# A change to a kernel

A Trainium2 kernel in Tile for eight cores. Each change is traced through the code before it is run; then its result is given, and at the end why.

## The inputs

From the reference program:

~~~python
kernel_name = 'mk_seq_preln_d1_jaxref_r8_780300'
~~~

The reference program's inputs, by name, type and shape, before any split over the cores:

~~~text
L0_attn_x: bfloat16 [1, 1024, 256]
L0_attn_W_q: bfloat16 [256, 256]
L0_attn_W_kv: bfloat16 [256, 256]
L0_attn_W_o: bfloat16 [256, 256]
L0_ffn_ln1_w: bfloat16 [256]
L0_ffn_ln2_w: bfloat16 [256]
L0_ffn_Wq: bfloat16 [256, 256]
L0_ffn_Wk: bfloat16 [256, 256]
L0_ffn_Wv: bfloat16 [256, 256]
L0_ffn_Wo: bfloat16 [256, 256]
L0_ffn_A: bfloat16 [256, 16]
L0_ffn_B: bfloat16 [16, 1024]
L0_ffn_W_in_base: bfloat16 [1024, 256]
L0_ffn_W_up_base: bfloat16 [1024, 256]
L0_ffn_W_down: bfloat16 [256, 1024]
~~~

## The kernel

This version passes the check below.

~~~python
import numpy as np
import ml_dtypes
from concourse import mybir
import concourse.bass as bass
from concourse.replica_groups import CoreAddress, get_dma_mask_from_physical, logical_to_physical_core_id
AF = mybir.ActivationFunctionType
AL = mybir.AluOpType
AX = mybir.AxisListType
BF = mybir.dt.bfloat16
F32 = mybir.dt.float32
EN = mybir.EngineType
NEG = -1.0e30
ONES2 = 1.0019378662109375
ALL8 = ("core_a", "core_b", "hbm")
def input_shard_spec():
    return {"L0_attn_x": (None, ALL8, None)}
def _constants():
    j = np.arange(8)
    d = np.arange(16)
    c = np.cos(2 * np.pi * np.outer(d, j) / 16)
    s = np.sin(2 * np.pi * np.outer(d, j) / 16)
    alt = (-1.0) ** d
    dre, dim = c / 4.0, -s / 4.0
    dim[:, 0] = alt / 4.0
    ga1, ga2, gb = c / 8.0, -c / 8.0, -s / 8.0
    ga1[:, 0] = 1.0 / 16
    ga2[:, 0] = alt / 16
    gb[:, 0] = 0.0
    e8 = np.eye(8)
    dft = np.concatenate([np.kron(e8, dre), np.kron(e8, dim)], 1)
    inv = np.concatenate([np.kron(e8, ga1), np.kron(e8, ga2), np.kron(e8, gb)], 1)
    w = np.array([1.0] + [2.0] * 7)
    ss = np.kron(np.eye(16), np.outer(w, np.ones(8)))
    ident = np.eye(128)
    i = np.arange(128)
    mask = np.where(i[None, :] <= i[:, None], 0.0, NEG)
    def halves(m):
        h = m.reshape(2, 64, 128).transpose(1, 0, 2).reshape(64, 256)
        return np.concatenate([h, h], 0)
    idh, mkh = halves(ident), halves(mask)
    for p in (63, 127):
        idh[p, 128:192], idh[p, 192:256] = 1.0, 0.0
        mkh[p, 192:256] = NEG
    bdm = (i[:, None] // 16 == np.arange(8)[None, :]).astype(float)
    crit = np.concatenate([dft, ident, ss], 1)
    rest = np.concatenate([inv, idh, mkh, bdm], 1)
    cen = np.concatenate([np.eye(256) - 1.0 / 256, np.full((256, 1), 1.0 / 256)], 1)
    sgn = np.concatenate([np.full((256,), -1.0), [1.0]])
    cen = np.concatenate([cen[:128], cen[128:], np.broadcast_to(sgn, (128, 257))], 1)
    before = (np.arange(8)[None, :] < np.arange(8)[:, None]).astype(np.float32)
    before = np.ascontiguousarray(np.broadcast_to(before[:, None, :], (8, 128, 8)))
    return crit.astype(ml_dtypes.bfloat16), rest.astype(ml_dtypes.bfloat16), cen.astype(ml_dtypes.bfloat16), before
def kernel(tc, ins, outs):
    nc = tc.nc
    out = outs[0]
    crit_np, rest_np, cen_np, before_np = _constants()
    crit_d = nc.inline_tensor(crit_np, name="c_crit")
    rest_d = nc.inline_tensor(rest_np, name="c_rest")
    cen_d = nc.inline_tensor(cen_np, name="c_cen")
    before_d = nc.inline_tensor(before_np, name="c_before")
    groups = [list(range(8))]
    mm = nc.tensor.matmul
    with tc.sbuf_pool(name="sb", bufs=1) as sb, tc.psum_pool(name="ps", bufs=1) as ps:
        uid = [0]
        def psum(tag, shape, dt=F32):
            uid[0] += 1
            return ps.tile(shape, dt, name=f"{tag}{uid[0]}", tag=tag, bufs={"nat": 2, "st": 3, "o": 1}[tag])
        def act(o, i, func, **kw):
            nc.scalar.activation(out=o, in_=i, func=func, **kw)
        def evac(eng, o, i):
            if eng == "a":
                act(o, i, AF.Copy)
            else:
                nc.vector.tensor_copy(out=o, in_=i)
        def sbt(name, shape, dt=BF):
            return sb.tile(shape, dt, name=name)
        x_sb = sbt("x_sb", [128, 256])
        crit = sbt("crit", [128, 384])
        rest = sbt("rest", [128, 712])
        cen = sbt("cen", [128, 771])
        wq1 = sbt("wq1", [128, 2, 256])
        wkv1 = sbt("wkv1", [128, 2, 256])
        wo1 = sbt("wo1", [128, 2, 256])
        before = sbt("before", [128, 8], F32)
        lnw = sbt("lnw", [128, 4])
        lnf = sbt("lnf", [128, 4], F32)
        wqk = sbt("wqk", [128, 4, 256])
        wv = sbt("wv", [128, 2, 256])
        woa = sbt("woa", [128, 2, 256])
        amat = sbt("amat", [128, 2, 16])
        bmat = sbt("bmat", [16, 1024])
        win = sbt("win", [128, 8, 256])
        wup = sbt("wup", [128, 8, 256])
        wdn = sbt("wdn", [128, 2, 1024])
        tot_all = sbt("tot_all", [128, 8, 2], F32)
        qk = sbt("qk", [128, 2, 8, 128])
        vall = sbt("vall", [128, 8, 34])
        mod_all = sbt("mod_all", [128, 8, 16])
        out_all = sbt("out_all", [128, 8, 256])
        wz = sbt("wz", [128, 128])
        eps = sbt("eps", [128, 2], F32)
        ones = sbt("ones", [128, 128], F32)
        mxt = [sbt(f"mxt{i}", [128, 3, 128]) for i in range(3)]
        dft, ident, ssw = crit[:, 0:128], crit[:, 128:256], crit[:, 256:384]
        inv = rest[:, 0:192]
        idh = rest[:, 192:448].rearrange("p (a b) -> p a b", a=2)
        mkh = rest[:, 448:704].rearrange("p (a b) -> p a b", a=2)
        bdm = rest[:, 704:712]
        order = tc.manual_schedule(engines={EN.PE, EN.Activation, EN.DVE, EN.Pool, EN.SP})
        coll = tc.collective(
            replica_groups=groups,
            shared_outs=[tot_all[:], qk[:], vall[:], mod_all[:], out_all[:]],
            sems=7,
        )
        with order:
            nc.scalar.preload_act_table_set("natural_log_exp_and_others")
            nc.sync.dma_start(out=x_sb[:], in_=ins["L0_attn_x"][0, :, :])
            nc.sync.dma_start(out=crit[:], in_=crit_d[:, :])
            nc.sync.dma_start(out=wkv1[:], in_=ins["L0_attn_W_kv"][:, :].rearrange("(b p) i -> p b i", p=128))
            nc.sync.dma_start(out=wq1[:], in_=ins["L0_attn_W_q"][:, :].rearrange("(b p) i -> p b i", p=128))
            nc.sync.dma_start(out=wo1[:], in_=ins["L0_attn_W_o"][:, :].rearrange("(b p) i -> p b i", p=128))
            nc.sync.dma_start(out=cen[:], in_=cen_d[:, :])
            nc.sync.dma_start(out=rest[:], in_=rest_d[:, :])
            nc.vector.memset(wz[:].bitcast(F32), 0.0)
            nc.vector.memset(eps[:, 0:1], 1e-5)
            nc.vector.memset(eps[:, 1:2], 1e-11)
            nc.vector.memset(qk[:, 0].rearrange("p a b -> p (a b)").bitcast(F32), 0.0)
            nc.gpsimd.memset(qk[:, 1].rearrange("p a b -> p (a b)").bitcast(F32), ONES2)
            nc.gpsimd.memset(vall[:].rearrange("p a b -> p (a b)").bitcast(F32), ONES2)
            for t in mxt:
                nc.gpsimd.memset(t[:].rearrange("p a b -> p (a b)").bitcast(F32), 0.0)
            nc.vector.memset(ones[:], 1.0)
            for n, key in enumerate(("L0_ffn_Wq", "L0_ffn_Wk")):
                nc.sync.dma_start(out=wqk[:, 2 * n:2 * n + 2, :], in_=ins[key][:, :].rearrange("(b p) i -> p b i", p=128))
            nc.sync.dma_start(out=wv[:], in_=ins["L0_ffn_Wv"][:, :].rearrange("(b p) i -> p b i", p=128))
            nc.sync.dma_start(out=woa[:], in_=ins["L0_ffn_Wo"][:, :].rearrange("(b p) i -> p b i", p=128))
            pid = nc.sync.partition_id()
            nc.sync.dma_start(out=before[:], in_=before_d[bass.ds(pid, 1), :, :].rearrange("a p r -> (a p) r"))
            nc.gpsimd.dma_start(out=amat[:], in_=ins["L0_ffn_A"][:, :].rearrange("(b p) i -> p b i", p=128))
            with nc.allow_non_contiguous_dma(reason="small strided parameter loads"):
                nc.gpsimd.dma_start(out=lnw[:, 0:2], in_=ins["L0_ffn_ln1_w"][:].rearrange("(b p) -> p b", p=128))
                nc.gpsimd.dma_start(out=lnw[:, 2:4], in_=ins["L0_ffn_ln2_w"][:].rearrange("(b p) -> p b", p=128))
            nc.gpsimd.tensor_copy(out=lnf[:], in_=lnw[:])
            nc.gpsimd.dma_start(out=bmat[:], in_=ins["L0_ffn_B"][:, :])
        with coll as cc, tc.manual_schedule(engines={EN.PE, EN.Activation, EN.DVE, EN.Pool, EN.SP}):
            st6 = sbt("st6", [128, 6], F32)
            mv = sbt("mv", [128, 2], F32)
            rs = sbt("rs", [128, 1], F32)
            xl = sbt("xl", [128, 256])
            nc.vector.bn_stats(out=st6[:], in_=x_sb[:])
            nc.vector.bn_aggr(out=mv[:], in_=st6[:])
            act(rs[:], mv[:, 1:2], AF.Ln, bias=eps[:, 0:1])
            act(rs[:], rs[:], AF.Exp, scale=-0.5)
            nc.vector.tensor_scalar(out=xl[:], in0=x_sb[:], scalar1=mv[:, 0:1], scalar2=rs[:], op0=AL.subtract, op1=AL.mult)
            dmean = sbt("dmean", [128, 2, 128])
            nc.gpsimd.tensor_scalar(out=dmean[:, 0], in0=ident, scalar1=mv[:, 0:1], scalar2=None, op0=AL.mult)
            dm32 = sbt("dm32", [128, 128], F32)
            nc.gpsimd.tensor_scalar(out=dm32[:], in0=ident, scalar1=mv[:, 0:1], scalar2=None, op0=AL.mult)
            nc.gpsimd.tensor_tensor(out=dmean[:, 1], in0=dm32[:], in1=dmean[:, 0], op=AL.subtract)
            wf = sbt("wf", [128, 2, 2, 2, 128])
            xt = sbt("xt", [128, 2, 128])
            ob = psum("o", [128, 512])
            def warm(n, dst=None):
                d = psum("st", [128, 128])[:] if dst is None else dst
                for _ in range(n):
                    mm(d, lhsT=wz[:], rhs=wz[:], start=True, stop=True)
            def fold(n, w):
                for ib in range(2):
                    p = psum("st", [128, 2, 128])
                    for o in range(2):
                        mm(p[:, :, 64 * o:64 * o + 64], lhsT=w[:, o, ib * 128:(ib + 1) * 128],
                           rhs=dft.rearrange("p (c f) -> p c f", c=2), start=True, stop=True)
                    evac("ad"[ib], wf[:, n, ib], p[:])
            def spectra(n):
                p = psum("nat", [128, 2, 128])[:]
                for c in range(2):
                    for ib in range(2):
                        mm(p[:, c, :], lhsT=wf[:, n, ib, c, :], rhs=xt[:, ib, :], start=ib == 0, stop=ib == 1)
                sq = sbt(f"sq{n}", [128, 2, 128])
                act(sq[:], p, AF.Square)
                return p, sq
            def norms(n, sq):
                s_p = psum("st", [128, 128])
                for c in range(2):
                    mm(s_p[:], lhsT=ssw, rhs=sq[:, c], start=c == 0, stop=c == 1)
                r = sbt(f"rn{n}", [128, 128], F32)
                act(r[:], s_p[:], AF.Ln)
                act(r[:], r[:], AF.Exp, scale=-0.5)
                return r
            warm(22)
            fold(0, wkv1)
            xt_p = psum("nat", [128, 2, 128], BF)
            for b in range(2):
                nc.tensor.transpose(xt_p[:, b, :], xl[:, b * 128:(b + 1) * 128], ident)
            nc.vector.tensor_copy(out=xt[:], in_=xt_p[:])
            fold(1, wq1)
            spk, sqk = spectra(0)
            spq, sqq = spectra(1)
            rk = norms(0, sqk)
            wot = sbt("wot", [128, 2, 257])
            for vb in range(2):
                p = psum("st", [128, 257])
                for o in range(2):
                    mm(p[:], lhsT=wo1[:, o, vb * 128:(vb + 1) * 128], rhs=cen[:, 257 * o:257 * o + 257], start=o == 0, stop=o == 1)
                nc.vector.tensor_copy(out=wot[:, vb], in_=p[:])
            wof = sbt("wof", [128, 3, 257])
            def wofold(m):
                p = psum("st", [128, 257])
                for vb in range(2):
                    mm(p[64 * vb:64 * vb + 64, :], lhsT=inv[:, 64 * m:64 * m + 64], rhs=wot[:, vb, :], start=True, stop=True)
                return p
            rq = norms(1, sqq)
            kn = sbt("kn", [128, 2, 128], F32)
            tot = sbt("tot", [128, 2], F32)
            for c in range(2):
                nc.vector.tensor_tensor_reduce(out=kn[:, c, :], in0=spk[:, c, :], in1=rk[:], scale=1.0, scalar=0.0,
                                               op0=AL.mult, op1=AL.add, accum_out=tot[:, c:c + 1])
            cc.remote_dma_broadcast_einops(tot_all[:], tot[:], remote_sem=cc.sems[0], repeat="R p c -> S p R c")
            cc.wait_inc(cc.sems[0], 16, acquire=[tot_all[:]])
            nc.vector.memset(win[0:1, 0, 0:1], 0.0)
            src = ins["L0_ffn_W_in_base"][:, :].rearrange("(b p) i -> p b i", p=128)
            for h in range(4):
                nc.sync.dma_start(out=win[:, 2 * h:2 * h + 2, :], in_=src[:, 2 * h:2 * h + 2, :])
            src = ins["L0_ffn_W_up_base"][:, :].rearrange("(b p) i -> p b i", p=128)
            for h in range(4):
                nc.sync.dma_start(out=wup[:, 2 * h:2 * h + 2, :], in_=src[:, 2 * h:2 * h + 2, :])
            src = ins["L0_ffn_W_down"][:, :].rearrange("(b p) i -> p b i", p=128)
            for b in range(2):
                for h in range(2):
                    nc.sync.dma_start(out=wdn[:, b, 512 * h:512 * h + 512], in_=src[:, b, 512 * h:512 * h + 512])
            w0 = wofold(0)
            act(wof[:, 0], w0[:], AF.Copy)
            w1 = wofold(1)
            act(wof[:, 1], w1[:], AF.Copy)
            w2 = wofold(2)
            act(wof[:, 2], w2[:], AF.Copy)
            x1_p = ob[:, 0:257]
            for z in range(2):
                mm(x1_p, lhsT=dmean[:, z], rhs=cen[:, 514:771], start=z == 0, stop=False)
            mm(x1_p[:, 0:256], lhsT=ident, rhs=x_sb[:], start=False, stop=False)
            qn = sbt("qn", [128, 2, 128], F32)
            kc = sbt("kc", [128, 2, 128], F32)
            nc.vector.tensor_tensor(out=qn[:], in0=spq, in1=rq[:, None, :].to_broadcast([128, 2, 128]), op=AL.mult)
            for c in range(2):
                nc.vector.tensor_tensor_scan(out=kc[:, c, :], data0=ones[:], data1=kn[:, c, :], initial=0.0, op0=AL.mult, op1=AL.add)
            wqkt = sbt("wqkt", [128, 2, 2, 2, 128])
            for n in range(2):
                tp = psum("st", [128, 2, 256], BF)
                for ib in range(2):
                    for vb in range(2):
                        nc.tensor.transpose(tp[:, ib, vb * 128:(vb + 1) * 128], wqk[:, 2 * n + vb, ib * 128:(ib + 1) * 128], ident)
                for ib in range(2):
                    evac("a", wqkt[:, n, ib].rearrange("p b (s d) -> p b s d", s=8), tp[:, ib].rearrange("p (s b d) -> p b s d", s=8, b=2))
            wint = sbt("wint", [128, 2, 1024])
            wupt = sbt("wupt", [128, 2, 1024])
            wdnt = sbt("wdnt", [128, 8, 256])
            def wtr(dst, src, ib, hf, eng):
                tp = psum("st", [128, 4, 128], BF)
                for f in range(4):
                    nc.tensor.transpose(tp[:, f, :], src[:, 4 * hf + f, ib * 128:(ib + 1) * 128], ident)
                evac(eng, dst[:, ib, 512 * hf:512 * hf + 512].rearrange("p (f c) -> p f c", f=4), tp[:])
            def wtd(q, eng):
                tp = psum("nat", [128, 4, 256], BF)
                for f in range(4):
                    for o in range(2):
                        fb = 4 * q + f
                        nc.tensor.transpose(tp[:, f, o * 128:(o + 1) * 128], wdn[:, o, fb * 128:(fb + 1) * 128], ident)
                evac(eng, wdnt[:, 4 * q:4 * q + 4, :], tp[:])
            pm = sbt("pm", [128, 2, 8], F32)
            pref = sbt("pref", [128, 2], F32)
            for c in range(2):
                nc.vector.tensor_tensor_reduce(out=pm[:, c, :], in0=tot_all[:, :, c], in1=before[:], scale=1.0, scalar=0.0,
                                               op0=AL.mult, op1=AL.add, accum_out=pref[:, c:c + 1])
            pr = sbt("pr", [128, 2, 2, 128])
            for c in range(2):
                nc.vector.scalar_tensor_tensor(out=pr[:, c], in0=kc[:, c:c + 1, :].to_broadcast([128, 2, 128]), scalar=pref[:, c:c + 1],
                                               in1=qn[:], op0=AL.add, op1=AL.mult)
            terms = [(0, 0, 0), (0, 1, 2), (1, 0, 2), (1, 1, 1)]
            for n, (kcix, qix, m) in enumerate(terms):
                mm(x1_p, lhsT=pr[:, kcix, qix, :], rhs=wof[:, m, :], start=False, stop=n == 3)
            rs2 = sbt("rs2", [128, 3], F32)
            junk = sbt("junk", [128, 256])
            act(junk[:], x1_p[:, 0:256], AF.Square, accum_out=rs2[:, 2:3])
            act(rs2[:, 0:1], rs2[:, 2:3], AF.Ln, scale=(1.0 + 1e-6) / 256, bias=eps[:, 1:2])
            act(rs2[:, 0:1], rs2[:, 0:1], AF.Exp, scale=-0.5)
            wtr(wint, win, 0, 0, "d")
            m_p = psum("st", [128, 2, 16])
            for vb in range(2):
                for o in range(2):
                    mm(m_p[:, vb, :], lhsT=woa[:, o, vb * 128:(vb + 1) * 128], rhs=amat[:, o, :], start=o == 0, stop=o == 1)
            m_sb = sbt("m_sb", [128, 2, 16])
            nc.vector.tensor_copy(out=m_sb[:], in_=m_p[:])
            bd = sbt("bd", [128, 2, 8, 16])
            for vb in range(2):
                nc.gpsimd.tensor_tensor(out=bd[:, vb], in0=m_sb[:, vb:vb + 1, :].to_broadcast([128, 8, 16]),
                                        in1=bdm[:, :, None].to_broadcast([128, 8, 16]), op=AL.mult)
            wtr(wint, win, 0, 1, "d")
            u = sbt("u", [128, 256])
            ut1 = sbt("ut1", [128, 2, 128])
            ut2 = sbt("ut2", [128, 2, 128])
            ut_p = []
            for b in range(2):
                sl = slice(b * 128, (b + 1) * 128)
                nc.vector.tensor_scalar(out=u[:, sl], in0=x1_p[:, sl], scalar1=rs2[:, 0:1], scalar2=None, op0=AL.mult)
                ut_p.append(psum("st", [128, 128], BF))
                nc.tensor.transpose(ut_p[b][:], u[:, sl], ident)
            for b in range(2):
                nc.vector.tensor_scalar(out=ut1[:, b], in0=ut_p[b][:], scalar1=lnf[:, b:b + 1], scalar2=None, op0=AL.mult)
            wvt_p = psum("st", [128, 2, 256])
            for ib in range(2):
                for vb in range(2):
                    mm(wvt_p[:, ib, vb * 128:(vb + 1) * 128], lhsT=wv[:, vb, ib * 128:(ib + 1) * 128],
                       rhs=bd[:, vb].rearrange("p h c -> p (h c)"), start=True, stop=True)
            wvt = sbt("wvt", [128, 2, 256])
            qk_s = [sbt(f"qk_s{b}", [128, 2, 128]) for b in range(2)]
            qk_p = [psum("nat", [128, 2, 128]) for b in range(2)]
            for ib in range(2):
                for b in range(2):
                    for n in range(2):
                        mm(qk_p[b][:, n, :], lhsT=wqkt[:, n, ib, b, :], rhs=ut1[:, ib, :], start=ib == 0 and n == 0, stop=ib == 1 and n == 1)
            for b in range(2):
                evac("da"[b], qk_s[b][:], qk_p[b][:])
            act(wvt[:], wvt_p[:], AF.Copy)
            for b in range(2):
                nc.vector.tensor_scalar(out=ut2[:, b], in0=ut_p[b][:], scalar1=lnf[:, 2 + b:3 + b], scalar2=None, op0=AL.mult)
            wtr(wint, win, 1, 0, "d")
            wtr(wint, win, 1, 1, "d")
            wtr(wupt, wup, 1, 1, "d")
            v_p = psum("st", [128, 256])
            for ib in range(2):
                mm(v_p[:], lhsT=ut1[:, ib, :], rhs=wvt[:, ib, :], start=ib == 0, stop=ib == 1)
            v_s = sbt("v_s", [128, 256])
            act(v_s[:], v_p[:], AF.Copy)
            for b in range(2):
                cc.remote_dma_broadcast_einops(qk[64 * b:64 * b + 16], qk_s[b][:], remote_sem=cc.sems[1], rearrange="R (S d) g t -> S d g R t")
            cc.remote_dma_broadcast_einops(vall[:, :, 1:33], v_s[:], remote_sem=cc.sems[2], rearrange="R t (S f) -> S t R f")
            cc.wait_inc(cc.sems[1], 32, acquire=[qk[:]])
            cc.wait_inc(cc.sems[2], 16, acquire=[vall[:]])
            act(rs2[:, 1:2], rs2[:, 2:3], AF.Ln, scale=1.0 / 256, bias=eps[:, 0:1])
            act(rs2[:, 1:2], rs2[:, 1:2], AF.Exp, scale=-0.5)
            r1 = sbt("r1", [128, 2], F32)
            nc.gpsimd.tensor_scalar(out=r1[:, 0:1], in0=rs2[:, 1:2], scalar1=1.0, scalar2=None, op0=AL.add)
            nc.vector.tensor_copy(out=r1[:, 1:2], in_=x1_p[:, 256:257])
            res = sbt("res", [128, 256], F32)
            wtr(wupt, wup, 0, 1, "d")
            act(res[:], x1_p[:, 0:256], AF.Identity, scale=r1[:, 0:1], bias=r1[:, 1:2])
            units = ((0, 1), (7,), (6,), (5,), (4,), (3,), (2,))
            blocks = [[(j, qt, kt) for j, qt in enumerate(un) for kt in range(qt + 1)] for un in units]
            o_f = ob[:, 0:272].rearrange("p (q c) -> p q c", q=8)
            pt = [sbt(f"pt{i}", [128, 2, 8, 128]) for i in range(3)]
            qm = [sbt(f"qm{i}", [128, 3, 128]) for i in range(3)]
            pts, qms = {}, {}
            od = ob[:, 384:512]
            def rows(h):
                return slice(64 * h, 64 * h + 64)
            def diag(p, r, c, natural):
                ops = []
                for z in range(2):
                    k = slice(64 * z, 64 * z + 64)
                    w, x = (idh[r, z, :], mkh[r, z, k]) if natural else (mkh[r, z, :], idh[r, z, k])
                    ops.append((64, lambda z=z, w=w, x=x: mm(p[:, c + 64 * z:c + 64 * z + 64], lhsT=w, rhs=x, start=False, stop=z == 1)))
                return ops
            def fill(i, h, p):
                r = rows(h)
                ops, red, c = [], [], 0
                for j, qt in enumerate(units[i]):
                    nk, base, k = qt + 1, c, 0
                    while k < nk:
                        n = min(nk - k, 4 - (c // 128) % 4)
                        ops.append((128 * n, lambda c=c, n=n, k=k, qt=qt, nk=nk: mm(
                            p[:, c:c + 128 * n], lhsT=qk[r, 0, qt, :], rhs=qk[r, 1, k:k + n, :], start=True, stop=k + n != nk)))
                        c += 128 * n
                        k += n
                    ops += diag(p, r, c - 128, True)
                    red.append((j, base, c))
                return ops, red
            def NAT(i, h):
                p = psum("nat", [128, 1024])
                ops, red = fill(i, h, p)
                def reduce():
                    for j, c0, c1 in red:
                        nc.vector.tensor_reduce(out=mxt[i % 3][:, j, 32 + 64 * h:33 + 64 * h], in_=p[:, c0:c1], axis=AX.X, op=AL.max, negate=True)
                return ops + [(0, reduce)]
            def NAT2(i):
                p = psum("nat", [128, 2, 512])
                a, red = fill(i, 0, p[:, 0])
                b, _ = fill(i, 1, p[:, 1])
                zipped(a, b)
                for j, c0, c1 in red:
                    nc.vector.tensor_reduce(out=mxt[i % 3][:, j, 32:128:64], in_=p[:, :, c0:c1], axis=AX.X, op=AL.max, negate=True)
            def MT(i):
                p = od.rearrange("p (a b) -> p a b", a=1) if len(units[i]) == 1 else psum("st", [128, 4, 128])
                for j, qt in enumerate(units[i]):
                    mm(p[:, j], lhsT=mxt[i % 3][:, j, :], rhs=ident, start=True, stop=False)
                    mm(p[:, j], lhsT=ident, rhs=qk[:, 0, qt, :], start=False, stop=True)
                n = len(units[i])
                qms[i] = (qm[i % 3][:, 0:n], p[:, 0:n])
            def EV(i, eng="a"):
                evac(eng, *qms[i])
            def ST(i, h, half=None):
                if half is None:
                    return ST(i, h, 0) + ST(i, h, 1)
                bl = blocks[i][4 * half:4 * half + 4]
                if not bl:
                    return []
                p = psum("st", [128, 512])
                pts[i, h, half] = (p[:].rearrange("p (s q) -> p s q", s=4), len(bl))
                return scores(i, h, bl, p)
            def scores(i, h, bl, p):
                r = rows(h)
                ops = []
                for s, (j, qt, kt) in enumerate(bl):
                    ops.append((128, lambda s=s, j=j, qt=qt, kt=kt: mm(p[:, 128 * s:128 * s + 128], lhsT=qk[r, 1, kt, :], rhs=qm[i % 3][r, j, :], start=True, stop=kt != qt)))
                    if kt == qt:
                        ops += diag(p, r, 128 * s, False)
                return ops
            def ST2(i):
                p = psum("nat", [128, 2, 4, 128])
                q = p[:].rearrange("p h s q -> p h (s q)")
                zipped(scores(i, 0, blocks[i], q[:, 0]), scores(i, 1, blocks[i], q[:, 1]))
                n = len(blocks[i])
                act(pt[i % 3][:, :, 0:n, :], p[:, :, 0:n], AF.Exp, scale=0.25)
            def EXP(i, h, half):
                if (i, h, half) in pts:
                    p, n = pts[i, h, half]
                    act(pt[i % 3][:, h, 4 * half:4 * half + n, :], p[:, 0:n], AF.Exp, scale=0.25)
            def zipped(*lists):
                ops, t = [list(x) for x in lists], [0] * len(lists)
                while any(ops):
                    n = min((k for k in range(len(ops)) if ops[k]), key=lambda k: t[k])
                    w, op = ops[n].pop(0)
                    t[n] += w
                    op()
            def PV(i, h):
                for s, (j, qt, kt) in enumerate(blocks[i]):
                    mm(last[:, 17 * h:17 * h + 17] if qt == 2 else o_f[:, qt - (qt > 2), 17 * h:17 * h + 17], lhsT=pt[i % 3][:, h, s, :], rhs=vall[:, kt, 17 * h:17 * h + 17],
                       start=kt == 0, stop=kt == qt)
            run = zipped
            ups = sbt("ups", [128, 8, 128])
            def proj(d, w, hf, stop):
                for fb in range(4):
                    for ib in range(2):
                        c = 512 * hf + 128 * fb
                        mm(d[:, fb, :], lhsT=w[:, ib, c:c + 128], rhs=ut2[:, ib, :],
                           start=fb == 0 and ib == 0, stop=stop and fb == 3 and ib == 1)
            def UP(hf, eng):
                d = psum("st", [128, 4, 128])
                proj(d, wupt, hf, True)
                evac(eng, ups[:, 4 * hf:4 * hf + 4], d[:])
            gate = []
            def GATE(hf):
                gate.append(psum("st", [128, 4, 128]))
                proj(gate[hf], wint, hf, False)
            rl = sbt("rl", [128, 8, 2], F32)
            on = sbt("on", [128, 8, 2, 16], F32)
            md = sbt("md", [128, 8, 16])
            def norm(o, q0, q1, parts):
                nc.vector.reciprocal(out=rl[:, q0:q1], in_=o[:, :, 0:34:33])
                nc.vector.tensor_tensor(out=on[:, q0:q1], in0=o[:, :, 1:33].rearrange("p q (h c) -> p q h c", h=2),
                                        in1=rl[:, q0:q1, :, None].to_broadcast([128, q1 - q0, 2, 16]), op=AL.mult)
                for d, p0, p1 in parts:
                    nc.vector.tensor_tensor(out=md[:, d:d + p1 - p0], in0=on[:, p0:p1, 0], in1=on[:, p0:p1, 1], op=AL.add)
            NAT2(0)
            run(NAT(1, 0))
            wtr(wupt, wup, 0, 0, "a")
            MT(0)
            EV(0)
            run(NAT(1, 1))
            zipped(ST(0, 1), ST(0, 0))
            EXP(0, 1, 0)
            EXP(0, 0, 0)
            run(NAT(2, 0))
            MT(1)
            EV(1)
            run(NAT(2, 1))
            wtr(wupt, wup, 1, 0, "a")
            for i in (1, 2):
                n, t = NAT(i + 2, 0), ST(i, 1)
                if i == 1:
                    run(t[:4])
                    t = t[4:]
                zipped(n, t)
                EXP(i, 1, 0)
                EXP(i, 1, 1)
                if i == 1:
                    PV(0, 1)
                    PV(0, 0)
                if i > 1:
                    PV(i - 1, 0)
                MT(i + 1)
                EV(i + 1)
                zipped(NAT(i + 2, 1), ST(i, 0))
                EXP(i, 0, 0)
                EXP(i, 0, 1)
                PV(i, 1)
            NAT2(5)
            zipped(ST(3, 1), ST(3, 0, 0))
            EXP(3, 1, 0)
            EXP(3, 1, 1)
            PV(2, 0)
            MT(4)
            EV(4)
            NAT2(6)
            EXP(3, 0, 0)
            run(ST(3, 0, 1))
            EXP(3, 0, 1)
            PV(3, 1)
            MT(5)
            EV(5)
            zipped(ST(4, 1, 0), ST(4, 0, 0))
            EXP(4, 1, 0)
            EXP(4, 0, 0)
            PV(3, 0)
            wtd(0, "d")
            MT(6)
            EV(6, "d")
            zipped(ST(4, 1, 1), ST(4, 0, 1))
            EXP(4, 1, 1)
            EXP(4, 0, 1)
            ST2(5)
            UP(0, "d")
            ST2(6)
            PV(4, 1)
            PV(4, 0)
            PV(5, 1)
            PV(5, 0)
            norm(o_f[:, 0:7], 0, 7, ((0, 0, 2), (3, 2, 7)))
            last = psum("st", [128, 34])
            GATE(0)
            PV(6, 1)
            PV(6, 0)
            norm(last[:, None, :], 7, 8, ((2, 7, 8),))
            nc.scalar.preload_act_table_set("silu_and_others")
            cc.remote_dma_broadcast_einops(mod_all[:], md[:], remote_sem=cc.sems[3], rearrange="R p S c -> S p R c")
            cc.wait_inc(cc.sems[3], 16, acquire=[mod_all[:]])
            GATE(1)
            ha_p = psum("nat", [16, 128])
            for ib in range(2):
                mm(ha_p[:], lhsT=amat[:, ib, :], rhs=ut2[:, ib, :], start=ib == 0, stop=ib == 1)
            hat = sbt("hat", [16, 128], F32)
            nc.vector.tensor_scalar(out=hat[:], in0=ha_p[:], scalar1=0.1, scalar2=None, op0=AL.mult)
            UP(1, "a")
            wtd(1, "d")
            mod_p = psum("nat", [16, 2, 512])
            for r in range(8):
                for z in range(2):
                    k = slice(64 * z, 64 * z + 64)
                    mm(mod_p[:, z, 0:64], lhsT=mod_all[k, r, :], rhs=ident[k, k], start=r == 0, stop=r == 7)
            th = sbt("th", [16, 2, 64], F32)
            act(th[:], mod_p[:, :, 0:64], AF.Tanh)
            warm(6, od)
            m2 = sbt("m2", [16, 128])
            nc.vector.tensor_tensor(out=m2[:], in0=th[:].rearrange("p a b -> p (a b)"), in1=hat[:], op=AL.mult)
            gs = sbt("gs", [128, 8, 128])
            gu = sbt("gu", [128, 8, 128])
            y_p = ob[:, 0:256]
            for fb in range(8):
                mm(gate[fb // 4][:, fb % 4, :], lhsT=bmat[:, fb * 128:(fb + 1) * 128], rhs=m2[:], start=False, stop=fb % 4 == 3)
            warm(8, od)
            for k in range(4):
                sl = slice(2 * k, 2 * k + 2)
                act(gs[:, sl], gate[k // 2][:, 2 * (k % 2):2 * (k % 2) + 2], AF.Silu)
                nc.vector.tensor_tensor(out=gu[:, sl], in0=gs[:, sl], in1=ups[:, sl], op=AL.mult)
                for fb in range(2 * k, 2 * k + 2):
                    mm(y_p, lhsT=gu[:, fb, :], rhs=wdnt[:, fb, :], start=fb == 0, stop=fb == 7)
            y = sbt("y", [128, 256])
            nc.vector.tensor_tensor(out=y[:], in0=y_p, in1=res[:], op=AL.add)
            parts = ((1, 3), (3, 6), (6, 8))
            for arm in tc.SwitchCoreId([EN.Pool, EN.SP]):
                rank = arm.logical % 8
                me = logical_to_physical_core_id(arm.logical, arm.node_id_4)
                root = logical_to_physical_core_id(arm.logical - rank, arm.node_id_4)
                dst = CoreAddress.from_physical(root)
                mask = get_dma_mask_from_physical(me, root)
                if rank == 0:
                    rows8 = out[0, :, :].rearrange("(r p) f -> p r f", r=8, p=128)
                    nc.sync.dma_start(out=rows8[:, 0, :], in_=y[:])
                    for n, (r0, r1) in enumerate(parts):
                        total = 0
                        for r in range(r0, r1):
                            src = logical_to_physical_core_id(arm.logical + r, arm.node_id_4)
                            total += bin(get_dma_mask_from_physical(src, root)).count("1")
                        cc.wait_inc(cc.sems[4 + n], total, acquire=[out_all[:, r0:r1, :]])
                        nc.sync.dma_start(out=rows8[:, r0:r1, :], in_=out_all[:, r0:r1, :])
                else:
                    part = next(n for n, (r0, r1) in enumerate(parts) if r0 <= rank < r1)
                    cc.remote_dma(out_all[:, rank, :], y[:], remote_sem=cc.sems[4 + part], pid=dst.pnc, routing_id=dst.rid, dma_engine_mask=mask)
~~~

## The check

Each version is built for the chip and then run in the instruction-level simulator with its race detector on. The run must end, and the outputs must be finite and agree with the reference within bounds. A version can fail by a data race, a semaphore race, a deadlock, NaN or inf, wrong values, a read of memory that it has not written, or a refusal by the build. The simulator fills memory that was never written with NaN and refuses most reads of bytes that still belong to an earlier tile. Tile gives a tile its slot at its first write; tiles of one tag take their slots in the order in which the code first writes them, while other ready work may be reordered; a deadlock over slots is found when the kernel is built.

## Change 1, to the kernel above

~~~diff
--- before.py
+++ after.py
@@ -140,8 +140,6 @@
             with nc.allow_non_contiguous_dma(reason="small strided parameter loads"):
                 nc.gpsimd.dma_start(out=lnw[:, 0:2], in_=ins["L0_ffn_ln1_w"][:].rearrange("(b p) -> p b", p=128))
                 nc.gpsimd.dma_start(out=lnw[:, 2:4], in_=ins["L0_ffn_ln2_w"][:].rearrange("(b p) -> p b", p=128))
-            nc.gpsimd.tensor_copy(out=lnf[:], in_=lnw[:])
-            nc.gpsimd.dma_start(out=bmat[:], in_=ins["L0_ffn_B"][:, :])
         with coll as cc, tc.manual_schedule(engines={EN.PE, EN.Activation, EN.DVE, EN.Pool, EN.SP}):
             st6 = sbt("st6", [128, 6], F32)
             mv = sbt("mv", [128, 2], F32)
@@ -196,13 +194,15 @@
             fold(1, wq1)
             spk, sqk = spectra(0)
             spq, sqq = spectra(1)
-            rk = norms(0, sqk)
             wot = sbt("wot", [128, 2, 257])
-            for vb in range(2):
+            def wotr(vb):
                 p = psum("st", [128, 257])
                 for o in range(2):
                     mm(p[:], lhsT=wo1[:, o, vb * 128:(vb + 1) * 128], rhs=cen[:, 257 * o:257 * o + 257], start=o == 0, stop=o == 1)
                 nc.vector.tensor_copy(out=wot[:, vb], in_=p[:])
+            wotr(0)
+            rk = norms(0, sqk)
+            wotr(1)
             wof = sbt("wof", [128, 3, 257])
             def wofold(m):
                 p = psum("st", [128, 257])
@@ -217,6 +217,8 @@
                                                op0=AL.mult, op1=AL.add, accum_out=tot[:, c:c + 1])
             cc.remote_dma_broadcast_einops(tot_all[:], tot[:], remote_sem=cc.sems[0], repeat="R p c -> S p R c")
             cc.wait_inc(cc.sems[0], 16, acquire=[tot_all[:]])
+            nc.gpsimd.tensor_copy(out=lnf[:], in_=lnw[:])
+            nc.gpsimd.dma_start(out=bmat[:], in_=ins["L0_ffn_B"][:, :])
             nc.vector.memset(win[0:1, 0, 0:1], 0.0)
             src = ins["L0_ffn_W_in_base"][:, :].rearrange("(b p) i -> p b i", p=128)
             for h in range(4):
@@ -240,9 +242,11 @@
             mm(x1_p[:, 0:256], lhsT=ident, rhs=x_sb[:], start=False, stop=False)
             qn = sbt("qn", [128, 2, 128], F32)
             kc = sbt("kc", [128, 2, 128], F32)
+            def scan(c):
+                nc.vector.tensor_tensor_scan(out=kc[:, c, :], data0=ones[:], data1=kn[:, c, :], initial=0.0, op0=AL.mult, op1=AL.add)
+            scan(0)
             nc.vector.tensor_tensor(out=qn[:], in0=spq, in1=rq[:, None, :].to_broadcast([128, 2, 128]), op=AL.mult)
-            for c in range(2):
-                nc.vector.tensor_tensor_scan(out=kc[:, c, :], data0=ones[:], data1=kn[:, c, :], initial=0.0, op0=AL.mult, op1=AL.add)
+            scan(1)
             wqkt = sbt("wqkt", [128, 2, 2, 2, 128])
             for n in range(2):
                 tp = psum("st", [128, 2, 256], BF)
@@ -294,7 +298,6 @@
             for vb in range(2):
                 nc.gpsimd.tensor_tensor(out=bd[:, vb], in0=m_sb[:, vb:vb + 1, :].to_broadcast([128, 8, 16]),
                                         in1=bdm[:, :, None].to_broadcast([128, 8, 16]), op=AL.mult)
-            wtr(wint, win, 0, 1, "d")
             u = sbt("u", [128, 256])
             ut1 = sbt("ut1", [128, 2, 128])
             ut2 = sbt("ut2", [128, 2, 128])
@@ -470,6 +473,7 @@
             EXP(0, 1, 0)
             EXP(0, 0, 0)
             run(NAT(2, 0))
+            wtr(wint, win, 0, 1, "a")
             MT(1)
             EV(1)
             run(NAT(2, 1))
~~~

### Trace

1. The hunks, in order:
 - The Pool copy `lnf` <- `lnw` and the Pool DMA into `bmat` leave the `order` block.
 - The `wot` loop becomes `wotr(vb)`, called as `wotr(0)`, `norms(0, sqk)`, `wotr(1)`; tag "st" (3 bufs) is taken in a new order.
 - `lnf` and `bmat` reappear after `cc.wait_inc(cc.sems[0], 16, ...)`.
 - `scan(0)`, `qn`, `scan(1)` replace `qn`, both scans, on DVE.
 - `wtr(wint, win, 0, 1, "d")` leaves the region before `u`, and returns with "a" after `run(NAT(2, 0))`.

2. `lnf`, first read: `scalar1=lnf[:, b:b + 1]` in the `ut1` loop, later in code than the moved copy. Its source `lnw` is filled by two gpsimd DMAs left in `order`. The copy still casts bf16 to F32 in SBUF on Pool, and Tile derives the DMA-to-Pool and Pool-to-DVE waits. The columns used are 0..1 and 2..3, all written.

3. `bmat` is read only in the final `mm(gate[fb // 4]...)`, columns 0..1023 over 16 partitions. The moved DMA writes [16, 1024], which is all of it, before that read in code. Is there a cycle if the `sems[0]` wait holds Pool? The engine of `wait_inc` is not printed. Even on Pool, the broadcast stands before both moved lines and depends on `tot` from DVE, and `tot` needs `kn`, `rk`, `spk`; none needs `lnf` or `bmat`. Every core sends before it waits. No cycle arises.

4. Does later Pool work suffer? `bd` needs `m_sb` and `bdm`, and follows the copy on Pool. The copy waits only for the `lnw` loads. It finishes.

5. "st" slots early on, numbered: warm 0, fold(0) 1 and 2, fold(1) 3 and 4. Now `wotr(0)` is 5, `norms(0)` 6, `wotr(1)` 7, `norms(1)` 8. Tile 5 needs 2 freed (DVE evac), 6 needs 3 (ACT evac), 7 needs 4 (DVE evac), 8 needs 5 (DVE `wot` copy). Each release precedes the waiting point on its engine. ACT runs the squares, then Ln/Exp; DVE runs wot 0, wot 1, then `kn`. `wot` is complete before `wofold(0)`. `norms(0)` needs `sqk`, already written by `spectra(0)`.

6. Scans: `scan(c)` reads `kn[:, c, :]`, written by the reduce loop, and `ones`, set by memset. `qn` reads `spq` and `rq`. Neither scan reads `qn`, and `pr` reads `kc` and `qn` after all three. The "nat" slot of `spq` is freed by `qn`, still before `qk_p`. Only independent DVE instructions swap.

7. Removed `wtr`, "st" from there: wtr(0,0) 0, m_p 1, ut_p 2 and 3, wvt_p 4, wtr(1,0) 5, wtr(1,1) 6, wup(1,1) 7, v_p 8. Could the long-lived `ut_p` pair block? wvt_p needs m_p freed, which the DVE copy `m_sb` does earlier. Tile 5 needs `ut_p[0]` freed by `ut2`; DVE reaches that after `ut1` and the `qk_s[0]` evacuation, whose matmuls precede wtr(1,0) on PE. Tile 6 needs `ut_p[1]`, freed by the next `ut2`. No wait points backwards.

8. Inserted `wtr`: "st" order is wup(0,0) A, MT(0) B, ST(0,1) C, ST(0,0) D, new E, wup(1,0) F, then the ST(1,1) halves G and H. MT(1) uses `od`, not "st". E needs B freed by `EV(0)`; F needs C, freed by `EXP(0, 1, 0)`; G needs D, freed by `EXP(0, 0, 0)`; H needs E, whose ACT evacuation stands right after `EXP(0, 0, 0)` and before `EV(1)`. ACT waits there only for PE transposes issued after NAT(2, 0). The NAT(2, 0) "nat" slot waits on DVE reductions, which need no new ACT work.

9. Are the `wint` bytes ready? The call writes `wint[:, 0, 512:1024]`. `GATE(0)` reads columns 0..511; `GATE(1)` reads 512..1023 and comes much later. Source `win[:, 4:8, 0:128]` comes from the h=2 and h=3 loads. The transposed tile is [128, 4, 128] BF, 1 KiB, one bank; ACT reads bf16 PSUM, which the Trainium skill's PSUM page allows, and writes SBUF. The transposes are unit-step pairs. The bank belongs to the tile alone, so the bits a transpose clears harm no open group.

10. Nothing found fails. The riskiest new use is tile E in the three-slot rotation, closed by `EV(0)` ahead of it and by its own evacuation ahead of `EV(1)`. The moved `lnf` copy still precedes every reader. The forecast is a pass, with the unprinted engine of the collective calls as the remaining doubt.

Verdict before the run: it passes the check (chance of passing: 90 in 100).

### Result

The version passed the check.

## Why change 1 passed

A near version read memory that it had not written, or went out of bounds:

~~~text
concourse.bass_interp.WorkerFailure: Worker process crashed during simulation: 1 (exit code 1), 2 (exit code 1), 3 (exit code 1), 4 (exit code 1), 5 (exit code 1), 6 (exit code 1), 7 (exit code 1), 8 (exit code 1)
Worker 1 raised RuntimeError: Attempt to read data for sbuf tensor wint_317 (id: 54) accessed memory that's uninitialized
(The other workers' errors are in this exception's `raised`, and on stderr.)
~~~

From that version to this one:

~~~diff
--- before.py
+++ after.py
@@ -474,4 +474,5 @@
             EXP(0, 0, 0)
             run(NAT(2, 0))
+            wtr(wint, win, 0, 1, "a")
             MT(1)
             EV(1)
~~~

`wint` [128, 2, 1024] is filled in four pieces by `wtr`, one per pair of `ib` and `hf`. The passing kernel before the change wrote piece (0, 1) with `wtr(wint, win, 0, 1, "d")` ahead of `u`. The change removes that line, and the only remaining writer of `wint[:, 0, 512:1024]` is `wtr(wint, win, 0, 1, "a")` after `run(NAT(2, 0))`.

`GATE(1)` reads those bytes: `proj` takes `c = 512 * hf + 128 * fb`, so columns 512 to 1023, for both `ib`. It stands much later, so the piece is written in time. `GATE(0)` reads only columns 0 to 511.

The near version lacks exactly that one line, and its message says `wint_317` "accessed memory that's uninitialized". The other three pieces are still written there, so the read is likely the first `ib=0` matmul of `GATE(1)`; the message does not name the instruction. The deciding rule, that a version can fail by a read of memory that it has not written, comes from the check and the message.

The move is also free of a slot cycle: the new "st" tile reuses the slot that `EV(0)` frees, and its own ACT evacuation precedes `EV(1)`. Behaviour on a chip: not run.

The trace in hindsight. The forecast was right. Step 9 decided it: it matched the moved call's `wint[:, 0, 512:1024]` with `GATE(1)`, which reads columns 512 to 1023, and left `GATE(0)` with 0 to 511. Step 8 closed the slot question, and its recount holds: tile E takes B's slot, F takes C's, G takes D's and H takes E's. Step 3 and step 10 left open which engine `wait_inc` holds; by the tools' rule it executes nothing by default and holds no engine, so the moved Pool copy and DMA were never behind it. Step 10 ranked slot reuse as the main risk, while the near run shows the missing write as what the inserted line prevents.

To carry over. When a change moves one of several calls that fill a buffer piecewise, list which piece each remaining call writes and find the first reader of the moved piece. Then check the pool slots at the call's new place.
